# A change to a kernel

A Trainium2 kernel in raw Bass. Each change is traced through the code before it is run; then its result is given, and at the end why.

## The inputs

The reference program's inputs, by name, type and shape:

~~~text
x: float32 [32, 64, 128]
ctx_1024: float32 [32, 64, 128]
mask_Bx1x1xS2_bk0: bool [32, 1, 1, 64]
L0_xattn_Wq: float32 [128, 128]
L0_xattn_Wk: float32 [128, 128]
L0_xattn_Wv: float32 [128, 128]
L0_xattn_Wo: float32 [128, 128]
L0_ffn_router_w: float32 [16, 128]
L0_ffn_router_bias: float32 [16]
L0_ffn_up_proj: float32 [16, 128, 64]
L0_ffn_gate_proj: float32 [16, 128, 64]
L0_ffn_down_proj: float32 [16, 64, 128]
L0_ffn_sh_gate: float32 [128, 128]
L0_ffn_sh_up: float32 [128, 128]
L0_ffn_sh_down: float32 [128, 128]
~~~

## The kernel

This version passes the check below. Parts that the changes do not touch are left out, as marked.

~~~python
from contextlib import ExitStack
import numpy as np
import concourse.bass as bass
from concourse import mybir
F32 = mybir.dt.float32
F32R = mybir.dt.float32r
U8 = mybir.dt.uint8
U32 = mybir.dt.uint32
ALU = mybir.AluOpType
ACT = mybir.ActivationFunctionType
AX_X = mybir.AxisListType.X
P = 128
BATCHES, S, D = 32, 64, 128
HEADS, DK = 16, 8
TOKENS = BATCHES * S
TILES = TOKENS // P
BPT = P // S
HG = HEADS // 2
HQ = HG // 2
QROWS = HQ * DK
ROWS = BPT * QROWS
PAIRS = HEADS // 2
DV = DK + 1
PW = 32
EXPERTS, E_DIM = 16, 64
EPAIRS = EXPERTS // 2
UNITS = EPAIRS + 1
GT = 4
GROUPS = TILES // GT
GN = GT * P
SPREADS = 4
LN_EPS = 1e-5
# ... lines 33 to 38 stand in the diff
    with stack:
        def sb(name, shape, dt=F32):
            return stack.enter_context(nc.sbuf_tensor(name, shape, dt))
        def sem(name):
            return stack.enter_context(nc.semaphore(name))
        consts_sb = sb("consts_sb", [P, P + HQ + 2 * BPT + EXPERTS])
        ident_sb = consts_sb[:, 0:P]
# ... lines 46 to 52 left out
        w_moe_sb = sb("w_moe_sb", [P, W_MOE])
        w_hi = sb("w_hi", [P, W_MOE], F32R)
        w_lo = sb("w_lo", [P, W_MOE], F32R)
        x_sb = sb("x_sb", [P, TILES, D])
        q_all = sb("q_all", [P, TILES, 2, S])
        k_all = sb("k_all", [P, TILES, 2, S])
        v_all = sb("v_all", [P, TILES, BPT, PAIRS, 2, DV])
# ... lines 60 to 66 stand in the diff
        share_key = sb("share_key", [P, BATCHES])
        valid_key = sb("valid_key", [P, BATCHES])
        ones_sb = sb("ones_sb", [P, P])
# ... lines 70 to 83 left out
        neg_half = sb("neg_half", [P, GT])
        eps_sb = sb("eps_sb", [P, GT])
        pause = sb("pause", [P, 8])
        q_blk = [sb(f"q_blk{p}", [P, 2, BPT, S]) for p in range(2)]
        k_blk = [sb(f"k_blk{p}", [P, 2, HQ, S]) for p in range(2)]
        pvt_sb = sb("pvt_sb", [P, 2 * P])
        smax = [sb(f"smax{p}", [P, HEADS]) for p in range(2)]
        prob = [sb(f"prob{p}", [P, HEADS * S]) for p in range(2)]
        prob_t = [sb(f"prob_t{p}", [P, PAIRS, P]) for p in range(2)]
        inv_den = [sb(f"inv_den{p}", [P, HEADS]) for p in range(2)]
        att = [sb(f"att{p}", [P, HEADS, DK]) for p in range(2)]
        att_t = [sb(f"att_t{p}", [P, P]) for p in range(2)]
        stats2 = [sb(f"stats2_{p}", [P, 6]) for p in range(2)]
        mv2 = [sb(f"mv2_{p}", [P, 2]) for p in range(2)]
        veps2 = [sb(f"veps2_{p}", [P, 1]) for p in range(2)]
        bias2 = [sb(f"bias2_{p}", [P, 1]) for p in range(2)]
        rstd2 = [sb(f"rstd2_{p}", [P, 1]) for p in range(2)]
        xn2 = [sb(f"xn2_{p}", [P, D]) for p in range(2)]
        xt2 = [sb(f"xt2_{p}", [P, P]) for p in range(2)]
        top_v = sb("top_v", [P, TILES, 8])
        top_i = sb("top_i", [P, TILES, 8], U32)
        top_f = sb("top_f", [P, TILES, 2])
        gap = sb("gap", [P, TILES])
        half_tanh = sb("half_tanh", [P, TILES])
        w_top = sb("w_top", [P, TILES, 2])
        comb = sb("comb", [P, TILES, EXPERTS])
        comb_b = sb("comb_b", [P, TILES, EXPERTS])
        sig = [sb(f"sig{p}", [P, GN]) for p in range(2)]
        hid_u = [sb(f"hid_u{p}", [P, GN]) for p in range(2)]
        hid = [sb(f"hid{k}", [P, GN]) for k in range(2)] + [cmix_sb[1]]
        hid_hi = [sb(f"hid_hi{k}", [P, GN], F32R) for k in range(3)]
# ... lines 115 to 121 stand in the diff
        s_mask_col = sem("s_mask_col")
        s_mask_row = sem("s_mask_row")
        s_wproj = sem("s_wproj")
        s_wmoe = sem("s_wmoe")
# ... lines 126 to 152 left out
        s_q_sb = sem("s_q_sb")
        s_k = sem("s_k")
        s_k_sb = sem("s_k_sb")
        s_blk = sem("s_blk")
        s_score = [sem(f"s_score{g}") for g in range(2)]
        s_max = [sem(f"s_max{g}") for g in range(2)]
        s_sub = [sem(f"s_sub{g}") for g in range(2)]
        s_exp = [sem(f"s_exp{g}") for g in range(2)]
        s_pt = [sem(f"s_pt{h}") for h in range(2)]
        s_pt_sb = [sem(f"s_pt_sb{h}") for h in range(2)]
        s_pvt = sem("s_pvt")
        s_pvt_sb = sem("s_pvt_sb")
        s_pv = sem("s_pv")
        s_iden = sem("s_iden")
        s_att = sem("s_att")
        s_at = sem("s_at")
        s_at_sb = sem("s_at_sb")
        s_wo = sem("s_wo")
        s_x1 = sem("s_x1")
        s_stat2 = sem("s_stat2")
        s_mv2 = sem("s_mv2")
        s_veps2 = sem("s_veps2")
        s_rstd2 = sem("s_rstd2")
        s_bias2 = sem("s_bias2")
        s_xn2 = sem("s_xn2")
        s_xt2 = sem("s_xt2")
        s_xt2_hi = sem("s_xt2_hi")
        s_xt2_lo = sem("s_xt2_lo")
        s_w_hi = sem("s_w_hi")
        s_w_lo = sem("s_w_lo")
        s_logit = sem("s_logit")
# ... lines 184 to 193 stand in the diff
        s_spread = [sem(f"s_spread{k}") for k in range(SPREADS)]
        s_gate = sem("s_gate")
# ... lines 196 to 211 left out
        score_ps = [banks[5], banks[6], banks[3]]
        def score_bank(tile, g):
            return score_ps[(2 * tile + g) % 3]
        pt_ps = [banks[7], banks[0]]
        pvt_ps = banks[1][:, 0:2 * P]
        pv_ps = banks[1][:, 2 * P:]
# ... lines 218 to 229 stand in the diff
        def pipeline(eng, step):
            for t in range(LEAD + 1, TILES):
                step(t, t % 2, lambda lag: 0 <= t - lag < TILES)
        def expert_slots(eng, slot, first):
            for m in range(first, UNITS):
                slot(0, m)
            with eng.Fori(0, GROUPS - 1) as i:
                for m in range(UNITS):
                    slot(i + 1, m)
            for m in range(2):
                slot(GROUPS, m)
# ... lines 241 to 248 left out
        def hid_pieces(g, m):
            last_unit = isinstance(g, int) and (g, m) == (GROUPS, 0)
            return [slice(h * GN // 2, (h + 1) * GN // 2) for h in range(2)] if last_unit else [slice(0, GN)]
        def wait_hid(eng, g, m):
            if m == 0:
                eng.wait_ge(s_hid_u, g * UNITS + 1)
            elif m > 0:
# ... lines 256 to 273 stand in the diff
        block = stack.enter_context(nc.Block())
        @block.sync
        def _(sp):
            sp.dma_start(x_sb[:, 0:GT, :], x_view[:, 0:GT, :]).then_inc(s_x[0], 16)
            sp.dma_start(consts_sb[:, :], consts).then_inc(s_const, 16)
            for p in range(2):
                sp.dma_start(ctxt_sb[p][:, :], ctx_t[:, p * GN:(p + 1) * GN]).then_inc(s_ctxt[p], 16)
                sp.dma_start(ctx_sb[p][:, :, :], ctx_view[:, p * GT:(p + 1) * GT, :]).then_inc(s_ctx[p], 16)
                sp.dma_start(x_sb[:, (p + 1) * GT:(p + 2) * GT, :], x_view[:, (p + 1) * GT:(p + 2) * GT, :]).then_inc(s_x[p + 1], 16)
            sp.dma_start(x_sb[:, 3 * GT:, :], x_view[:, 3 * GT:, :]).then_inc(s_x[3], 16)
            for p in range(2):
                g = p + 2
                sp.wait_ge(s_ctxv, g - 1)
                sp.dma_start(ctx_sb[p][:, :, :], ctx_view[:, g * GT:(g + 1) * GT, :]).then_inc(s_ctx[p], 16)
# ... lines 288 to 302 stand in the diff
            def store_result(n):
                sp.wait_ge(s_y, n + 1)
                tiles = slice(n * GT, (n + 1) * GT) if n < GROUPS - 1 else last_half(n - (GROUPS - 1))
                sp.dma_start(out_view[:, tiles, :], x_sb[:, tiles, :]).then_inc(s_out, 16)
# ... lines 307 to 315 stand in the diff
            for n in range(GROUPS - 1, GROUPS + 1):
                store_result(n)
            sp.wait_ge(s_out, 16 * (GROUPS + 1))
        @block.gpsimd
        def _(pool):
            nc.gpsimd.memset(ones_sb[:, :], 1.0).then_inc(s_half, 1)
            nc.gpsimd.memset(neg_half[:, :], -0.5).then_inc(s_half, 1)
            nc.gpsimd.memset(eps_sb[:, :], LN_EPS).then_inc(s_half, 1)
# ... lines 324 to 370 left out
            pool.wait_ge(s_q_sb, GROUPS)
            pool.wait_ge(s_k_sb, GROUPS)
            LOW_WEIGHTS = ((0, 1, 2), (3, 4), (5, 6), (7, 8))
            def low_weights(u):
                cols = slice(u * W_UNIT, (u + 1) * W_UNIT)
# ... lines 376 to 409 stand in the diff
            act.dma_start(mrow8[:, :], mask_row.broadcast_to([P, TOKENS])).then_inc(s_mask_row, 16)
            act.dma_start(w_att_sb[:, :], w_att).then_inc(s_wproj, 16)
            def mask_row_of(g):
                nc.scalar.copy(mix_all[:, g * GT:(g + 1) * GT, :].rearrange("p t k -> p (t k)"),
                               mrow8[:, g * GN:(g + 1) * GN]).then_inc(s_mrow, 1)
# ... lines 415 to 425 left out
            def project(g, p):
# ... lines 427 to 434 left out
                else:
                    peel(step, LEAD)
                act.wait_ge(s_q, g + 1)
                nc.scalar.copy(q_all[:, g * GT:(g + 1) * GT, :, :].rearrange("p t g s -> p g t s"),
                               q_ps[:, :].rearrange("p (g t s) -> p g t s", g=2, t=GT)).then_inc(s_q_sb, 1)
                act.wait_ge(s_k, g + 1)
# ... lines 441 to 489 stand in the diff
            def silu(g, m):
                n, r = g * UNITS + m, m % 2
# ... lines 492 to 495 left out
            def high_part(g, m):
                n, k = g * UNITS + m, (m - 1) % 3
                wait_hid(act, g, m - 1)
                if exists(g, m, back=4):
# ... lines 500 to 508 stand in the diff
                    nc.scalar.copy(moe_t[:, :], moe_ps[:, :]).then_inc(s_moe_sb, 1)
                if exists(g, m):
                    silu(g, m)
# ... lines 512 to 531 stand in the diff
                nc.scalar.copy(moe_t[:, cols], moe_ps[:, cols]).then_inc(s_moe_sb, 1)
        @block.vector
        def _(dve):
            def norm1(g, p):
                dve.wait_ge(s_x[g], 16)
                for i in range(GT):
                    nc.vector.bn_stats(stats1[p][:, i, :], x_sb[:, g * GT + i, :]).then_inc(s_stat1, 1)
# ... lines 539 to 565 left out
            nc.vector.tensor_tensor(
                inv_half[:, :].rearrange("p (t b) -> p t b", b=BPT), inv_valid[:, :].rearrange("p (t b) -> p t b", b=BPT),
                half_mask_sb.rearrange("p (o b) -> p o b", o=1).broadcast_to([P, TILES, BPT]), ALU.mult).then_inc(s_ihalf, 1)
# ... lines 569 to 572 left out
            for e in range(2):
                rows = slice(e * S, (e + 1) * S)
# ... lines 575 to 647 stand in the diff
                    peel(step, LEAD)
                if g + 1 < GROUPS:
                    norm1(g + 1, 1 - p)
                dve.wait_ge(s_v, g + 1)
                for b in range(BPT):
                    rows = slice(b * S, (b + 1) * S)
                    share = share_key[rows, g * GT * BPT:(g + 1) * GT * BPT].rearrange("p (t b) -> p t b", b=BPT)
                    for e in range(2):
                        last = nc.vector.tensor_tensor(
# ... lines 657 to 688 left out
            def slot(g, m):
                if exists(g, m):
                    product(g, m)
                if exists(g, m, back=1):
                    low_part(g, m)
                if exists(g, m) and m > 0:
                    weighted(g, m)
# ... lines 696 to 716 stand in the diff
                nc.vector.tensor_tensor(rows, yt_half[h][:, 0:GN // 2].rearrange("p (t d) -> p t d", d=D), rows,
                                        ALU.add).then_inc(s_y, 1)
        @block.tensor
        def _(pe):
# ... lines 721 to 768 left out
            def values_as_rows(t):
                pe.wait_ge(s_pvt_sb, t + 1)
                for g in range(2):
                    last = nc.tensor.transpose(pv_ps[:, g * P:(g + 1) * P], pvt_sb[:, g * P:(g + 1) * P], ident_sb)
                last.then_inc(s_pv, 1)
            def attention_transposed(t, p):
                pe.wait_ge(s_att, t + 1)
                if t > 0:
                    pe.wait_ge(s_x1, t)
                nc.tensor.transpose(at_ps, att[p][:, :, :].rearrange("p h d -> p (h d)"), ident_sb).then_inc(s_at, 1)
            def output_projection(t, p):
                pe.wait_ge(s_at_sb, t + 1)
# ... lines 781 to 803 stand in the diff
                        for b in range(BPT):
                            last = nc.tensor.matmul(
# ... lines 806 to 861 stand in the diff
                project(g, g % 2, first=g == 0)
            def three_products(out, w_parts, moving_parts, start, stop):
                (wh, wl), (mh, ml) = w_parts, moving_parts
                for k, (w, moving) in enumerate(((wh, mh), (wh, ml), (wl, mh))):
                    last = nc.tensor.matmul(out, w, moving, start=start and k == 0, stop=stop and k == 2)
                return last
            def sums_as_rows():
# ... lines 869 to 879 stand in the diff
                if m == 0:
                    pe.wait_ge(s_xt2_lo, g * GT + GT)
                if isinstance(g, int):
                    pe.wait_ge(s_w_lo, m + 1)
                if exists(g, m, back=2):
                    pe.wait_ge(s_sig, n - back_to_buffer(m) + 1)
                three_products(gate_ps[r][:, :], (w_slice(w_hi, m, 0), w_slice(w_lo, m, 0)), x_parts(g),
                               True, True).then_inc(s_gate, 1)
            def up(g, m):
                n, r = g * UNITS + m, m % 2
                if exists(g, m, back=2):
                    pe.wait_ge(s_hid_u, n - back_to_buffer(m) + 1)
                three_products(up_ps[r][:, :], (w_slice(w_hi, m, 1), w_slice(w_lo, m, 1)), x_parts(g),
                               True, True).then_inc(s_up, 1)
            def x_parts(g):
                return xt2_hi[:, bass.ds(g * GN, GN)], xt2_lo[:, bass.ds(g * GN, GN)]
            def slot(g, m):
                if exists(g, m):
                    gate(g, m)
# ... lines 899 to 905 stand in the diff
                    u = (m - 2) % UNITS
                    if u == 0 and exists(g, m, back=UNITS):
                        pe.wait_ge(s_moe_sb, g)
                    for h, cols in enumerate(hid_pieces(g, m - 1)):
                        pe.wait_ge(s_hid_lo, n - 1 + h)
                        last = three_products(moe_ps[:, cols], (w_slice(w_hi, u, 2), w_slice(w_lo, u, 2)),
                                              (hid_hi[u % 3][:, cols], hid_lo[u % 3][:, cols]), u == 0,
                                              u == UNITS - 1 and cols.stop == GN)
# ... lines 914 to 939 stand in the diff
                    c = (h * GT // 2 + k) * P
                    last = nc.tensor.transpose(yt_half[h][:, k * P:(k + 1) * P], moe_t[:, c:c + P], ident_sb)
                last.then_inc(s_yt, 1)
# ... lines 943 to 950 left out
    gate = np.concatenate([a["L0_ffn_sh_gate"].T[:, None, :], pairs(a["L0_ffn_gate_proj"])], axis=1)
    up = np.concatenate([a["L0_ffn_sh_up"].T[:, None, :], pairs(a["L0_ffn_up_proj"])], axis=1)
    down = np.concatenate([a["L0_ffn_sh_down"].T[:, None, :],
                           a["L0_ffn_down_proj"].reshape(EPAIRS, P, D).transpose(1, 0, 2)], axis=1)
# ... lines 955 to 982 left out
~~~

## The check

Each version is built for the chip and then run in the instruction-level simulator with its race detector on. The run must end, and the outputs must be finite and agree with the reference within bounds. A version can fail by a data race, a semaphore race, a deadlock, NaN or inf, wrong values, a read of memory that it has not written, or a refusal by the build. The simulator fills memory that was never written with NaN and refuses most reads of bytes that still belong to an earlier tile. The race detector takes semaphore waits and drains, with what follows from them, as order. Queue order serves between TensorE's matmuls and transposes, except in the row-tile case below; on another engine it does not order a compute instruction's write after an earlier compute instruction's read, whatever the distance. It also counts as data races, when nothing orders them, two engines on one PSUM bank and 32-partition quadrant, reads included; two matmuls from different row tiles of one tiling mode into one bank and quadrant; and two Pool instructions in which different Q7 cores both read or both write the same 16 partitions, the cores being counted from each operand's start partition. A wait on an engine's compute instruction covers its earlier compute instructions. Most reads of SBUF or PSUM bytes last written under another tensor's name are refused, padding included.

## Change 1, to the kernel above

~~~diff
--- before.py
+++ after.py
@@ -33,6 +33,7 @@
 W_MOE = 3 * UNITS * P
 W_UNIT = 3 * P
 W_STEP = W_MOE // TILES
+PARTS = (slice(0, GT), slice(GT, 2 * GT), slice(2 * GT, TILES))
 SCORE_SCALE = float(DK) ** 0.5
 def build_program(nc, x, ctx_nat, ctx_t, mask_row, mask_col, w_att, w_moe, consts, out):
     stack = ExitStack()
@@ -60,7 +61,7 @@
         mix_all = sb("mix_all", [P, TILES, P])
         xt2_hi = sb("xt2_hi", [P, TOKENS], F32R)
         xt2_lo = sb("xt2_lo", [P, TOKENS], F32R)
-        comb_t = [sb(f"comb_t{h}", [P, P]) for h in range(2)]
+        comb_t = [sb(f"comb_t{h}", [(part.stop - part.start) * EXPERTS, P]) for h, part in enumerate(PARTS)]
         mrow8 = sb("mrow8", [P, TOKENS], U8)
         mcol8 = sb("mcol8", [P, TILES + BATCHES], U8)
         valid_col = sb("valid_col", [P, TILES])
@@ -115,7 +116,7 @@
         hid_lo = [sb(f"hid_lo{k}", [P, GN], F32R) for k in range(3)]
         moe_t = cmix_sb[0]
         spread = [mix_all[:, k * GT:(k + 1) * GT, :].rearrange("p t k -> p (t k)") for k in range(SPREADS)]
-        w_rows = nc.dram_tensor("w_rows", [2, EXPERTS, TILES // 2, P], F32).ap()
+        w_rows = nc.dram_tensor("w_rows", [EXPERTS, TILES, P], F32).ap()
         banks = [stack.enter_context(nc.psum_tensor(f"bank{i}", [P, GN], F32)) for i in range(8)]
         s_x = [sem(f"s_xload{g}") for g in range(GROUPS)]
         s_const = sem("s_const")
@@ -184,10 +185,10 @@
         s_top_v = sem("s_top_v")
         s_top_i = sem("s_top_i")
         s_top_f = sem("s_top_f")
-        s_route = [sem(f"s_route{h}") for h in range(2)]
+        s_route = [sem(f"s_route{h}") for h in range(len(PARTS))]
         s_tanh = sem("s_tanh")
         s_w_top = sem("s_w_top")
-        s_comb = [sem(f"s_comb{h}") for h in range(2)]
+        s_comb = [sem(f"s_comb{h}") for h in range(len(PARTS))]
         s_ct = sem("s_ct")
         s_ct_sb = sem("s_ct_sb")
         s_w_rows = sem("s_w_rows")
@@ -218,12 +219,12 @@
         at_ps, wo_ps, tail_ps = banks[2][:, 0:P], banks[2][:, P:2 * P], banks[4][:, 0:P]
         gate_ps = [banks[5], banks[7]]
         up_ps = [banks[6], banks[0]]
-        logit_ps = banks[4][:, P:P + EXPERTS]
-        ct_ps = [banks[3][:, 0:P], banks[2][:, 2 * P:3 * P]]
+        logit_ps = banks[2][:, 2 * P:2 * P + EXPERTS]
+        ct_ps = [banks[4][0:GT * EXPERTS, 2 * P:3 * P], banks[4][0:GT * EXPERTS, 2 * P:3 * P], banks[2][:, 0:P]]
         moe_ps = banks[3]
         yt_ps = banks[4]
         yt_half = [banks[4], banks[1]]
-        LEAD, TRAIL = -1, 4
+        LEAD = -1
         STEPS = 4
         def peel(step, t):
             step(t, t % 2, lambda lag: 0 <= t - lag < TILES)
@@ -256,18 +257,18 @@
                 eng.wait_ge(s_hid, g * EPAIRS + m)
             else:
                 eng.wait_ge(s_hid, g * EPAIRS + (m + 1))
-        def half_tiles(half):
-            return slice(half * TILES // 2, (half + 1) * TILES // 2)
-        def weigh_experts(ops, half):
-            tiles = half_tiles(half)
+        def weigh_experts(part):
+            tiles = PARTS[part]
             for k, dst in ((0, comb), (1, comb_b)):
-                last = ops.tensor_tensor(dst[:, tiles, :], dst[:, tiles, :],
-                                         w_top[:, tiles, k:k + 1].broadcast_to([P, TILES // 2, EXPERTS]), ALU.mult)
-            last.then_inc(s_route[half], 1)
-        def join_experts(eng, ops, half):
-            tiles = half_tiles(half)
-            eng.wait_ge(s_route[half], 1)
-            ops.tensor_tensor(comb[:, tiles, :], comb[:, tiles, :], comb_b[:, tiles, :], ALU.add).then_inc(s_comb[half], 1)
+                last = nc.gpsimd.tensor_tensor(dst[:, tiles, :], dst[:, tiles, :],
+                                               w_top[:, tiles, k:k + 1].broadcast_to([P, tiles.stop - tiles.start, EXPERTS]),
+                                               ALU.mult)
+            last.then_inc(s_route[part], 1)
+        def join_experts(pool, part):
+            tiles = PARTS[part]
+            pool.wait_ge(s_route[part], 1)
+            nc.gpsimd.tensor_tensor(comb[:, tiles, :], comb[:, tiles, :], comb_b[:, tiles, :], ALU.add)\
+                .then_inc(s_comb[part], 1)
         def w_slice(w, u, kind):
             c = (3 * u + kind) * P
             return w[:, c:c + P]
@@ -288,15 +289,15 @@
                 sp.wait_ge(s_v, g - 1)
                 sp.dma_start(ctxt_sb[p][:, :], ctx_t[:, g * GN:(g + 1) * GN]).then_inc(s_ctxt[p], 16)
             sp.dma_start(w_moe_sb[:, :], w_moe).then_inc(s_wmoe, 16)
-            def store_rows(half):
-                sp.wait_ge(s_ct_sb, half + 1)
-                sp.dma_start(w_rows[half].rearrange("e t k -> t e k"), comb_t[half][:, :]).then_inc(s_w_rows, 16)
+            def store_rows(part):
+                sp.wait_ge(s_ct_sb, part + 1)
+                sp.dma_start(w_rows[:, PARTS[part], :].rearrange("e t k -> t e k"), comb_t[part][:, :]).then_inc(s_w_rows, 16)
             def spread_weights(n):
                 g, pair = divmod(n, EPAIRS)
                 if n >= SPREADS:
                     sp.wait_ge(s_hid, n - SPREADS + 1)
                 for e in range(2):
-                    rows = w_rows[g // 2, 2 * pair + e, (g % 2) * GT:(g % 2 + 1) * GT, :]
+                    rows = w_rows[2 * pair + e, g * GT:(g + 1) * GT, :]
                     sp.dma_start(spread[n % SPREADS][e * E_DIM:(e + 1) * E_DIM, :],
                                  rows.rearrange("(o t) k -> o (t k)", o=1).broadcast_to([E_DIM, GN]))\
                         .then_inc(s_spread[n % SPREADS], 16)
@@ -307,9 +308,13 @@
             store_rows(0)
             sp.wait_ge(s_w_rows, 16)
             for n in range(GROUPS * EPAIRS):
+                if n == SPREADS:
+                    store_rows(1)
+                if n == EPAIRS:
+                    sp.wait_ge(s_w_rows, 32)
                 if n == EPAIRS + SPREADS:
-                    store_rows(1)
-                    sp.wait_ge(s_w_rows, 32)
+                    store_rows(2)
+                    sp.wait_ge(s_w_rows, 48)
                 spread_weights(n)
                 if n >= EPAIRS and n % EPAIRS == SPREADS + 1:
                     store_result(n // EPAIRS - 1)
@@ -376,34 +381,58 @@
                 pool.wait_ge(s_w_hi, min(TILES, -(-(u + 1) * W_UNIT // W_STEP)))
                 nc.gpsimd.tensor_tensor(w_lo[:, cols], w_moe_sb[:, cols], w_hi[:, cols].bitcast(F32),
                                         ALU.subtract).then_inc(s_w_lo, 1)
+            def high_weights(t):
+                cols = bass.ds(t * W_STEP, W_STEP)
+                nc.gpsimd.tensor_copy(w_hi[:, cols], w_moe_sb[:, cols]).then_inc(s_w_hi, 1)
+            def norm2(t, p):
+                pool.wait_ge(s_mv2, t + 1)
+                nc.gpsimd.tensor_tensor(veps2[p][:, :], mv2[p][:, 1:2], eps_sb[:, 0:1], ALU.add).then_inc(s_veps2, 1)
+                pool.wait_ge(s_veps2, t + 1)
+                nc.gpsimd.tensor_tensor(rstd2[p][:, :], veps2[p][:, :], neg_half[:, 0:1], ALU.pow).then_inc(s_rstd2, 1)
+                pool.wait_ge(s_rstd2, t + 1)
+                nc.gpsimd.tensor_scalar(bias2[p][:, :], mv2[p][:, 0:1], rstd2[p][:, :], -1.0, ALU.mult,
+                                        ALU.mult).then_inc(s_bias2, 1)
+            def low_tokens(t, p):
+                cols = bass.ds(t * P, P)
+                pool.wait_ge(s_xt2_hi, t + 1)
+                nc.gpsimd.tensor_tensor(xt2_lo[:, cols], xt2[p][:, :], xt2_hi[:, cols].bitcast(F32),
+                                        ALU.subtract).then_inc(s_xt2_lo, 1)
+            def weigh_part(part):
+                pool.wait_ge(s_w_top, part + 1)
+                weigh_experts(part)
+                join_experts(pool, part)
             def step(t, p, on):
                 if on(-2):
                     q_block(t + 2, p, first=False)
                 if on(2):
-                    pool.wait_ge(s_mv2, t - 1)
-                    nc.gpsimd.tensor_tensor(veps2[p][:, :], mv2[p][:, 1:2], eps_sb[:, 0:1], ALU.add).then_inc(s_veps2, 1)
-                    pool.wait_ge(s_veps2, t - 1)
-                    nc.gpsimd.tensor_tensor(rstd2[p][:, :], veps2[p][:, :], neg_half[:, 0:1],
-                                            ALU.pow).then_inc(s_rstd2, 1)
-                    pool.wait_ge(s_rstd2, t - 1)
-                    nc.gpsimd.tensor_scalar(bias2[p][:, :], mv2[p][:, 0:1], rstd2[p][:, :], -1.0, ALU.mult,
-                                            ALU.mult).then_inc(s_bias2, 1)
+                    norm2(t - 2, p)
+                if on(0):
+                    high_weights(t)
                 if on(-2):
                     k_blocks(t + 2, p)
-                elif t - (TILES - 2) < len(LOW_WEIGHTS):
-                    for u in LOW_WEIGHTS[t - (TILES - 2)]:
+                elif t == TILES - 2:
+                    for u in range(3):
                         low_weights(u)
-                if on(3):
-                    cols = bass.ds((t - 3) * P, P)
-                    pool.wait_ge(s_xt2_hi, t - 2)
-                    nc.gpsimd.tensor_tensor(xt2_lo[:, cols], xt2[1 - p][:, :], xt2_hi[:, cols].bitcast(F32),
-                                            ALU.subtract).then_inc(s_xt2_lo, 1)
+                elif t == TILES - 1:
+                    for u in range(3, 5):
+                        low_weights(u)
+                if on(4):
+                    low_tokens(t - 4, p)
+                if t in (2 * GT + 2, 3 * GT + 2):
+                    weigh_part(t // GT - 2)
+            pool.wait_ge(s_wmoe, 16)
             pipeline(pool, step)
-            for t in range(TILES, TILES + TRAIL):
-                peel(step, t)
-            pool.wait_ge(s_w_top, 2)
-            weigh_experts(nc.gpsimd, 1)
-            join_experts(pool, nc.gpsimd, 1)
+            norm2(TILES - 2, 0)
+            low_tokens(TILES - 4, 0)
+            low_weights(5)
+            low_weights(6)
+            low_tokens(TILES - 3, 1)
+            low_weights(7)
+            low_weights(8)
+            norm2(TILES - 1, 1)
+            low_tokens(TILES - 2, 0)
+            low_tokens(TILES - 1, 1)
+            weigh_part(2)
         @block.scalar
         def _(act):
             act.dma_start(mcol8[:, :], mask_col).then_inc(s_mask_col, 16)
@@ -441,49 +470,53 @@
                 nc.scalar.copy(k_all[:, g * GT:(g + 1) * GT, :, :].rearrange("p t g s -> p g t s"),
                                k_ps[:, :].rearrange("p (g t s) -> p g t s", g=2, t=GT)).then_inc(s_k_sb, 1)
             mask_ctx(0)
+            def transposed(t, p, h):
+                act.wait_ge(s_pt[h], t + 1)
+                nc.scalar.copy(prob_t[p][:, h * GT:(h + 1) * GT, :],
+                               pt_ps[h][:, :].rearrange("p (j q) -> p j q", q=P)).then_inc(s_pt_sb[h], 1)
+            def exponentials(t, p, g):
+                act.wait_ge(s_sub[g], t + 1)
+                nc.scalar.activation(prob[p][:, g * GN:(g + 1) * GN], prob[p][:, g * GN:(g + 1) * GN], ACT.Exp,
+                                     scale=SCORE_SCALE).then_inc(s_exp[g], 1)
+            def attention_to_sbuf(t, p):
+                act.wait_ge(s_at, t + 1)
+                nc.scalar.copy(att_t[p][:, :], at_ps[:, 0:P]).then_inc(s_at_sb, 1)
+            def normalized(t, p):
+                act.wait_ge(s_bias2, t + 1)
+                nc.scalar.activation(xn2[p][:, :], x_sb[:, bass.ds(t, 1), :].rearrange("p o d -> p (o d)"),
+                                     ACT.Identity, scale=rstd2[p][:, :], bias=bias2[p][:, :]).then_inc(s_xn2, 1)
+            def values_to_sbuf(t):
+                act.wait_ge(s_pvt, t + 1)
+                nc.scalar.copy(pvt_sb[:, :], pvt_ps).then_inc(s_pvt_sb, 1)
+            def tokens_to_sbuf(t, p):
+                act.wait_ge(s_xt2, t + 1)
+                cols = bass.ds(t * P, P)
+                nc.scalar.copy(xt2[p][:, :], tail_ps[:, 0:P])
+                nc.scalar.copy(xt2_hi[:, cols], tail_ps[:, 0:P]).then_inc(s_xt2_hi, 1)
             def step(t, p, on):
                 q = 1 - p
-                if isinstance(t, int) and t == TILES - 4:
-                    tanh_of(0)
+                if t in (2 * GT + 1, 3 * GT + 1):
+                    tanh_of(t // GT - 2)
                 if on(0):
-                    cols = bass.ds(t * W_STEP, W_STEP)
-                    nc.scalar.copy(w_hi[:, cols], w_moe_sb[:, cols]).then_inc(s_w_hi, 1)
-                def transposed(h):
-                    act.wait_ge(s_pt[h], t + 1)
-                    nc.scalar.copy(prob_t[p][:, h * GT:(h + 1) * GT, :],
-                                   pt_ps[h][:, :].rearrange("p (j q) -> p j q", q=P)).then_inc(s_pt_sb[h], 1)
-                def exponentials(g):
-                    act.wait_ge(s_sub[g], t + 2)
-                    nc.scalar.activation(prob[q][:, g * GN:(g + 1) * GN], prob[q][:, g * GN:(g + 1) * GN], ACT.Exp,
-                                         scale=SCORE_SCALE).then_inc(s_exp[g], 1)
+                    transposed(t, p, 0)
+                    transposed(t, p, 1)
+                if on(1):
+                    attention_to_sbuf(t - 1, q)
+                if on(2):
+                    normalized(t - 2, p)
+                if on(-1):
+                    exponentials(t + 1, q, 0)
                 if on(0):
-                    transposed(0)
+                    values_to_sbuf(t)
                 if on(3):
-                    act.wait_ge(s_xt2, t - 2)
-                    cols = bass.ds((t - 3) * P, P)
-                    nc.scalar.copy(xt2[q][:, :], tail_ps[:, 0:P])
-                    nc.scalar.copy(xt2_hi[:, cols], tail_ps[:, 0:P]).then_inc(s_xt2_hi, 1)
-                if on(0):
-                    transposed(1)
-                if on(1):
-                    act.wait_ge(s_at, t)
-                    nc.scalar.copy(att_t[q][:, :], at_ps[:, 0:P]).then_inc(s_at_sb, 1)
-                if on(2):
-                    act.wait_ge(s_bias2, t - 1)
-                    nc.scalar.activation(xn2[p][:, :], x_sb[:, bass.ds(t - 2, 1), :].rearrange("p o d -> p (o d)"),
-                                         ACT.Identity, scale=rstd2[p][:, :], bias=bias2[p][:, :]).then_inc(s_xn2, 1)
+                    tokens_to_sbuf(t - 3, q)
+                if t in (2 * GT + 3,):
+                    weights_to_sbuf(0)
                 if on(-1):
-                    exponentials(0)
-                if on(0):
-                    act.wait_ge(s_pvt, t + 1)
-                    nc.scalar.copy(pvt_sb[:, :], pvt_ps).then_inc(s_pvt_sb, 1)
-                if on(-1):
-                    exponentials(1)
-                if isinstance(t, int) and t == TILES - 1:
-                    weights_to_sbuf(0)
-            def tanh_of(half):
-                tiles = slice(half * TILES // 2, (half + 1) * TILES // 2)
-                act.wait_ge(s_top_f, (half + 1) * GROUPS // 2)
+                    exponentials(t + 1, q, 1)
+            def tanh_of(part):
+                tiles = PARTS[part]
+                act.wait_ge(s_top_f, tiles.stop // GT)
                 nc.scalar.activation(half_tanh[:, tiles], gap[:, tiles], ACT.Tanh, scale=0.5).then_inc(s_tanh, 1)
             for g in range(GROUPS):
                 project(g, g % 2)
@@ -500,9 +533,9 @@
                     act.wait_ge(s_down, n - 3)
                 for cols in hid_pieces(g, m):
                     nc.scalar.copy(hid_hi[k][:, cols], hid[k][:, cols]).then_inc(s_hid_hi, 1)
-            def weights_to_sbuf(half):
-                act.wait_ge(s_ct, half + 1)
-                nc.scalar.copy(comb_t[half][:, :], ct_ps[half]).then_inc(s_ct_sb, 1)
+            def weights_to_sbuf(part):
+                act.wait_ge(s_ct, part + 1)
+                nc.scalar.copy(comb_t[part][:, :], ct_ps[part]).then_inc(s_ct_sb, 1)
             def slot(g, m):
                 if m == 2 and exists(g, m, back=UNITS):
                     act.wait_ge(s_down, g * UNITS)
@@ -512,20 +545,33 @@
                 if exists(g, m, back=1):
                     high_part(g, m)
                 if isinstance(g, int) and (g, m) == (0, UNITS - 1):
-                    weights_to_sbuf(1)
-            act.wait_ge(s_wmoe, 16)
-            pipeline(act, step)
+                    weights_to_sbuf(2)
+            for t in range(LEAD + 1, TILES - 1):
+                peel(step, t)
+            t, p = TILES - 1, (TILES - 1) % 2
+            transposed(t, p, 0)
+            transposed(t, p, 1)
+            attention_to_sbuf(t - 1, 1 - p)
             silu(0, 0)
             silu(0, 1)
-            peel(step, TILES)
+            values_to_sbuf(t)
             high_part(0, 1)
+            tokens_to_sbuf(t - 3, 1 - p)
+            weights_to_sbuf(1)
+            normalized(t - 2, p)
             slot(0, 2)
-            peel(step, TILES + 1)
+            normalized(t - 1, 1 - p)
             slot(0, 3)
-            peel(step, TILES + 2)
+            attention_to_sbuf(t, p)
+            tokens_to_sbuf(t - 2, p)
             slot(0, 4)
-            tanh_of(1)
-            expert_slots(act, slot, 5)
+            normalized(t, p)
+            tokens_to_sbuf(t - 1, 1 - p)
+            slot(0, 5)
+            tokens_to_sbuf(t, p)
+            slot(0, 6)
+            tanh_of(2)
+            expert_slots(act, slot, 7)
             act.wait_ge(s_down, GROUPS * UNITS)
             for h in range(2):
                 cols = slice(h * GN // 2, (h + 1) * GN // 2)
@@ -575,73 +621,83 @@
                 nc.vector.tensor_copy(
                     v_all[rows, :, :, :, e, DK].rearrange("p t b j -> p (t b) j"),
                     share_key[rows, :].rearrange("p (c o) -> p c o", o=1).broadcast_to([S, BATCHES, PAIRS])).then_inc(s_vden, 1)
-            def top_two(half):
-                tiles = half_tiles(half)
-                shape = [P, TILES // 2, EXPERTS]
+            def top_two(part):
+                tiles = PARTS[part]
+                shape = [P, tiles.stop - tiles.start, EXPERTS]
                 iota_bc = iota_sb.rearrange("p (o e) -> p o e", o=1).broadcast_to(shape)
-                dve.wait_ge(s_top_f, (half + 1) * GROUPS // 2)
+                dve.wait_ge(s_top_f, tiles.stop // GT)
                 for k, dst in ((0, comb), (1, comb_b)):
                     nc.vector.tensor_tensor(dst[:, tiles, :], iota_bc, top_f[:, tiles, k:k + 1].broadcast_to(shape),
                                             ALU.is_equal)
-            def two_weights(half):
-                dve.wait_ge(s_tanh, half + 1)
+            def two_weights(part):
+                dve.wait_ge(s_tanh, part + 1)
                 for k, sign in ((0, -0.5), (1, 0.5)):
-                    last = nc.vector.tensor_scalar(w_top[:, half_tiles(half), k], half_tanh[:, half_tiles(half)], sign, 0.5,
+                    last = nc.vector.tensor_scalar(w_top[:, PARTS[part], k], half_tanh[:, PARTS[part]], sign, 0.5,
                                                    ALU.mult, ALU.add)
                 last.then_inc(s_w_top, 1)
+            def residual(t, p):
+                x1 = x_sb[:, t, :]
+                dve.wait_ge(s_wo, t + 1)
+                nc.vector.tensor_tensor(x1, x1, wo_ps[:, 0:D], ALU.add).then_inc(s_x1, 1)
+            def moments2(t, p):
+                dve.wait_ge(s_x1, t + 1)
+                nc.vector.memset(pause[:, 4 + p:5 + p], 0.0)
+                nc.vector.bn_stats(stats2[p][:, :], x_sb[:, t, :]).then_inc(s_stat2, 1)
+            def mean_and_variance(t, p):
+                dve.wait_ge(s_stat2, t + 1)
+                nc.vector.memset(pause[:, 6 + p:7 + p], 0.0)
+                nc.vector.bn_aggr(mv2[p][:, :], stats2[p][:, :]).then_inc(s_mv2, 1)
+            def largest(t):
+                dve.wait_ge(s_logit, t + 1)
+                nc.vector.max(top_v[:, t, :], logit_ps).then_inc(s_top_v, 1)
+            def largest_index(t, p):
+                dve.wait_ge(s_top_v, t + 1)
+                nc.vector.memset(pause[:, 2 + p:3 + p], 0.0)
+                nc.vector.max_index(top_i[:, t, :], top_v[:, t, :], logit_ps).then_inc(s_top_i, 1)
+                if t % GT == GT - 1:
+                    tiles = slice(t + 1 - GT, t + 1)
+                    nc.vector.tensor_tensor(gap[:, tiles], top_v[:, tiles, 1], top_v[:, tiles, 0], ALU.subtract)
+                    dve.wait_ge(s_top_i, t + 1)
+                    nc.vector.tensor_copy(top_f[:, tiles, :], top_i[:, tiles, 0:2]).then_inc(s_top_f, 1)
+            def attention(t, p):
+                pv = pv_ps.rearrange("p (j w) -> p j w", w=PW)[:, :, 0:2 * DV].rearrange("p j (e d) -> p j e d", e=2)
+                dve.wait_ge(s_pv, t + 1)
+                nc.vector.reciprocal(inv_den[p][:, :].rearrange("p (j e) -> p j e", e=2), pv[:, :, :, DK]).then_inc(s_iden, 1)
+                dve.wait_ge(s_iden, t + 1)
+                nc.vector.tensor_tensor(
+                    att[p][:, :, :].rearrange("p (j e) d -> p j e d", e=2), pv[:, :, :, 0:DK],
+                    inv_den[p][:, :].rearrange("p (j e o) -> p j e o", e=2, o=1).broadcast_to([P, PAIRS, 2, DK]),
+                    ALU.mult).then_inc(s_att, 1)
+            def below_maximum(t, p, g):
+                score = score_bank(t, g)[:, :].rearrange("p (h s) -> p h s", s=S)
+                dve.wait_ge(s_score[g], t + 1)
+                nc.vector.tensor_reduce(smax[p][:, g * HG:(g + 1) * HG], score, AX_X, ALU.max).then_inc(s_max[g], 1)
+                dve.wait_ge(s_max[g], t + 1)
+                nc.vector.tensor_tensor(
+                    prob[p][:, g * GN:(g + 1) * GN].rearrange("p (h s) -> p h s", s=S), score,
+                    smax[p][:, g * HG:(g + 1) * HG].rearrange("p (h o) -> p h o", o=1).broadcast_to([P, HG, S]),
+                    ALU.subtract).then_inc(s_sub[g], 1)
             def step(t, p, on):
                 q = 1 - p
                 if on(2):
-                    x1 = x_sb[:, bass.ds(t - 2, 1), :].rearrange("p o d -> p (o d)")
-                    dve.wait_ge(s_wo, t - 1)
-                    nc.vector.tensor_tensor(x1, x1, wo_ps[:, 0:D], ALU.add).then_inc(s_x1, 1)
-                if on(4):
-                    dve.wait_ge(s_logit, t - 3)
-                    nc.vector.max(top_v[:, t - 4, :], logit_ps).then_inc(s_top_v, 1)
+                    residual(t - 2, p)
+                if on(5):
+                    largest(t - 5)
                 if on(2):
-                    dve.wait_ge(s_x1, t - 1)
-                    nc.vector.memset(pause[:, 4 + p:5 + p], 0.0)
-                    nc.vector.bn_stats(stats2[p][:, :], x1).then_inc(s_stat2, 1)
-                if on(4):
-                    dve.wait_ge(s_top_v, t - 3)
-                    nc.vector.memset(pause[:, 2 + q:3 + q], 0.0)
-                    nc.vector.max_index(top_i[:, t - 4, :], top_v[:, t - 4, :], logit_ps).then_inc(s_top_i, 1)
+                    moments2(t - 2, p)
+                if on(5):
+                    largest_index(t - 5, q)
                 if on(2):
-                    dve.wait_ge(s_stat2, t - 1)
-                    nc.vector.memset(pause[:, 6 + p:7 + p], 0.0)
-                    nc.vector.bn_aggr(mv2[p][:, :], stats2[p][:, :]).then_inc(s_mv2, 1)
-                if on(4) and (t - 3) % GT == 0:
-                    tiles = slice(t - 3 - GT, t - 3)
-                    nc.vector.tensor_tensor(gap[:, tiles], top_v[:, tiles, 1], top_v[:, tiles, 0], ALU.subtract)
-                    dve.wait_ge(s_top_i, t - 3)
-                    nc.vector.tensor_copy(top_f[:, tiles, :], top_i[:, tiles, 0:2]).then_inc(s_top_f, 1)
+                    mean_and_variance(t - 2, p)
                 if on(1):
-                    pv = pv_ps.rearrange("p (j w) -> p j w", w=PW)[:, :, 0:2 * DV].rearrange("p j (e d) -> p j e d", e=2)
-                    dve.wait_ge(s_pv, t)
-                    nc.vector.reciprocal(inv_den[q][:, :].rearrange("p (j e) -> p j e", e=2), pv[:, :, :, DK]).then_inc(s_iden, 1)
-                    dve.wait_ge(s_iden, t)
-                    nc.vector.tensor_tensor(
-                        att[q][:, :, :].rearrange("p (j e) d -> p j e d", e=2), pv[:, :, :, 0:DK],
-                        inv_den[q][:, :].rearrange("p (j e o) -> p j e o", e=2, o=1).broadcast_to([P, PAIRS, 2, DK]),
-                        ALU.mult).then_inc(s_att, 1)
+                    attention(t - 1, q)
                 if on(-1):
-                    for g in range(2):
-                        score = score_bank(t + 1, g)[:, :].rearrange("p (h s) -> p h s", s=S)
-                        dve.wait_ge(s_score[g], t + 2)
-                        nc.vector.tensor_reduce(smax[q][:, g * HG:(g + 1) * HG], score, AX_X, ALU.max).then_inc(s_max[g], 1)
-                        dve.wait_ge(s_max[g], t + 2)
-                        nc.vector.tensor_tensor(
-                            prob[q][:, g * GN:(g + 1) * GN].rearrange("p (h s) -> p h s", s=S), score,
-                            smax[q][:, g * HG:(g + 1) * HG].rearrange("p (h o) -> p h o", o=1).broadcast_to([P, HG, S]),
-                            ALU.subtract).then_inc(s_sub[g], 1)
-                if isinstance(t, int) and t == TILES - 4:
-                    top_two(0)
-                if isinstance(t, int) and t == TILES - 3:
-                    two_weights(0)
-                if isinstance(t, int) and t == TILES - 2:
-                    dve.wait_ge(s_w_top, 1)
-                    weigh_experts(nc.vector, 0)
-                    join_experts(dve, nc.vector, 0)
+                    below_maximum(t + 1, q, 0)
+                    below_maximum(t + 1, q, 1)
+                if t in (2 * GT, 3 * GT):
+                    top_two(t // GT - 2)
+                if t in (2 * GT + 1, 3 * GT + 1):
+                    two_weights(t // GT - 2)
             for g in range(GROUPS):
                 p = g % 2
                 if g == GROUPS - 1:
@@ -696,21 +752,36 @@
                 if m == 3 and exists(g, m, back=UNITS):
                     result(g - 1)
             pipeline(dve, step)
-            peel(step, TILES)
+            t, p = TILES - 1, (TILES - 1) % 2
             product(0, 0)
+            residual(t - 1, 1 - p)
+            largest(t - 4)
+            moments2(t - 1, 1 - p)
+            largest_index(t - 4, p)
+            mean_and_variance(t - 1, 1 - p)
             product(0, 1)
-            peel(step, TILES + 1)
             low_part(0, 1)
             weighted(0, 1)
+            attention(t, p)
             slot(0, 2)
-            peel(step, TILES + 2)
+            largest(t - 3)
+            largest_index(t - 3, 1 - p)
             slot(0, 3)
-            peel(step, TILES + 3)
+            largest(t - 2)
+            largest_index(t - 2, p)
+            residual(t, p)
+            moments2(t, p)
+            mean_and_variance(t, p)
             slot(0, 4)
+            largest(t - 1)
+            largest_index(t - 1, 1 - p)
             slot(0, 5)
-            top_two(1)
-            two_weights(1)
-            expert_slots(dve, slot, 6)
+            largest(t)
+            largest_index(t, p)
+            slot(0, 6)
+            top_two(2)
+            two_weights(2)
+            expert_slots(dve, slot, 7)
             for h in range(2):
                 rows = x_sb[:, last_half(h), :]
                 dve.wait_ge(s_yt, GROUPS + h)
@@ -781,23 +852,24 @@
                 nc.tensor.matmul(wo_ps, att_t[p][:, :], wo_sb, start=True, stop=True).then_inc(s_wo, 1)
             def norm_transposed(t, p):
                 pe.wait_ge(s_xn2, t + 1)
-                if not (isinstance(t, int) and t < 1):
+                if t > 0:
+                    pe.wait_ge(s_xt2_hi, t)
+                nc.tensor.transpose(tail_ps, xn2[p][:, :], ident_sb).then_inc(s_xt2, 1)
+            def router(t, p, summed):
+                pe.wait_ge(s_xt2_hi, t + 1)
+                pe.wait_ge(s_x1, summed)
+                if t > 0:
                     pe.wait_ge(s_top_i, t)
-                nc.tensor.transpose(tail_ps, xn2[p][:, :], ident_sb).then_inc(s_xt2, 1)
-            def router(t, p):
-                pe.wait_ge(s_xt2_hi, t + 1)
                 nc.tensor.matmul(logit_ps, ones_sb[:, :], bias_row_sb, start=True, stop=False)
                 nc.tensor.matmul(logit_ps, xt2[p][:, :], wr_sb, start=False, stop=True).then_inc(s_logit, 1)
-            def step(t, p, on):
-                q = 1 - p
-                once = isinstance(t, int)
-                def transposes(h):
-                    pe.wait_ge(s_exp[h], t + 1)
-                    for j in range(GT):
-                        c = (h * GT + j) * P
-                        last = nc.tensor.transpose(pt_ps[h][:, j * P:(j + 1) * P], prob[p][:, c:c + P], ident_sb)
-                    last.then_inc(s_pt[h], 1)
-                def values(h):
+            def transposes(t, p, h):
+                pe.wait_ge(s_exp[h], t + 1)
+                for j in range(GT):
+                    c = (h * GT + j) * P
+                    last = nc.tensor.transpose(pt_ps[h][:, j * P:(j + 1) * P], prob[p][:, c:c + P], ident_sb)
+                last.then_inc(s_pt[h], 1)
+            def values(t, p):
+                for h in range(2):
                     pe.wait_ge(s_pt_sb[h], t + 1)
                     for c in range(GT):
                         j = h * GT + c
@@ -806,56 +878,51 @@
                                 pvt_ps[c * PW:c * PW + 2 * DV, h * P + b * S:h * P + (b + 1) * S],
                                 v_all[:, t, b, j, :, :].rearrange("p e d -> p (e d)"),
                                 prob_t[p][:, j, b * S:(b + 1) * S], start=True, stop=True, tile_position=(0, c * PW))
-                    return last
-                def scores():
-                    for j in range(2):
-                        for g in range(2):
-                            freed = 2 * (t + 1) + g - 3
-                            if j == 0 and freed >= 0:
-                                pe.wait_ge(s_sub[freed % 2], freed // 2 + 1)
-                            rows = slice(g * ROWS, (g + 1) * ROWS)
-                            last = nc.tensor.matmul(score_bank(t + 1, g)[:, j * HQ * S:(j + 1) * HQ * S],
-                                                    q_blk[q][rows, j, :, :].rearrange("p b s -> p (b s)"),
-                                                    k_blk[q][rows, j, :, :].rearrange("p h s -> p (h s)"),
-                                                    start=True, stop=True, tile_position=(g * ROWS, 0))
-                            if j == 1:
-                                last.then_inc(s_score[g], 1)
-                if on(-1):
-                    pe.wait_ge(s_blk, t + 2)
-                    if t == 0:
-                        pe.wait_ge(s_q_sb, GROUPS)
-                    scores()
-                else:
-                    pe.wait_ge(s_sub[0], TILES)
-                    gate(0, 0)
-                if on(0):
-                    transposes(0)
+                last.then_inc(s_pvt, 1)
+            def scores(t, p):
+                for j in range(2):
+                    for g in range(2):
+                        freed = 2 * t + g - 3
+                        if j == 0 and freed >= 0:
+                            pe.wait_ge(s_sub[freed % 2], freed // 2 + 1)
+                        rows = slice(g * ROWS, (g + 1) * ROWS)
+                        last = nc.tensor.matmul(score_bank(t, g)[:, j * HQ * S:(j + 1) * HQ * S],
+                                                q_blk[p][rows, j, :, :].rearrange("p b s -> p (b s)"),
+                                                k_blk[p][rows, j, :, :].rearrange("p h s -> p (h s)"),
+                                                start=True, stop=True, tile_position=(g * ROWS, 0))
+                        if j == 1:
+                            last.then_inc(s_score[g], 1)
+            def step(t, p, on):
+                q = 1 - p
+                pe.wait_ge(s_blk, t + 2)
+                if t == 0:
+                    pe.wait_ge(s_q_sb, GROUPS)
+                scores(t + 1, q)
                 if on(1):
-                    if once and t == 1:
+                    if t == 1:
                         pe.wait_ge(s_v_sb, GROUPS)
                     values_as_rows(t - 1)
+                if on(0):
+                    transposes(t, p, 0)
+                    transposes(t, p, 1)
+                if on(4):
+                    router(t - 4, p, t - 1)
+                if t == 2 * GT + 3:
+                    weights_as_rows(0)
                 if on(3):
                     norm_transposed(t - 3, q)
-                if not on(-1):
-                    pe.wait_ge(s_sub[1], TILES)
-                    up(0, 0)
-                if on(0):
-                    transposes(1)
                 if on(1):
                     attention_transposed(t - 1, q)
-                if on(3):
-                    router(t - 3, q)
-                if on(1):
-                    output_projection(t - 1, q)
                 if on(0):
                     if t == 0:
                         pe.wait_ge(s_vden, 2)
                     if t % GT == 0:
                         pe.wait_ge(s_v_sb, t // GT + 1)
-                    values(0)
-                    values(1).then_inc(s_pvt, 1)
-                if once and t == TILES - 1:
-                    weights_as_rows(0)
+                    values(t, p)
+                if on(1):
+                    output_projection(t - 1, q)
+                if t == 2 * GT + 3:
+                    pe.wait_ge(s_ct_sb, 1)
             for g in range(GROUPS):
                 if g == GROUPS - 1:
                     peel(step, LEAD)
@@ -869,11 +936,11 @@
                 for k in range(GT):
                     last = nc.tensor.transpose(yt_ps[:, k * P:(k + 1) * P], moe_t[:, k * P:(k + 1) * P], ident_sb)
                 last.then_inc(s_yt, 1)
-            def weights_as_rows(half):
-                pe.wait_ge(s_comb[half], 1)
-                if half == 1:
+            def weights_as_rows(part):
+                pe.wait_ge(s_comb[part], 1)
+                if part == 2:
                     pe.wait_ge(s_x1, TILES)
-                nc.tensor.transpose(ct_ps[half], comb[:, half_tiles(half), :].rearrange("p t e -> p (t e)"),
+                nc.tensor.transpose(ct_ps[part], comb[:, PARTS[part], :].rearrange("p t e -> p (t e)"),
                                     ident_sb).then_inc(s_ct, 1)
             def gate(g, m):
                 n, r = g * UNITS + m, m % 2
@@ -899,7 +966,8 @@
                     up(g, m)
                 down(g, m)
                 if isinstance(g, int) and (g, m) == (0, UNITS - 1):
-                    weights_as_rows(1)
+                    pe.wait_ge(s_top_i, TILES)
+                    weights_as_rows(2)
             def down(g, m):
                 n = g * UNITS + m
                 if exists(g, m, back=2):
@@ -914,26 +982,52 @@
                     last.then_inc(s_down, 1)
                     if u == 0 and exists(g, m, back=UNITS):
                         sums_as_rows()
-            pipeline(pe, step)
+            for t in range(LEAD + 1, TILES - 1):
+                peel(step, t)
+            t, p = TILES - 1, (TILES - 1) % 2
+            pe.wait_ge(s_sub[0], TILES)
+            gate(0, 0)
+            transposes(t, p, 0)
+            values_as_rows(t - 1)
+            pe.wait_ge(s_sub[1], TILES)
+            up(0, 0)
+            router(t - 4, p, t - 1)
+            transposes(t, p, 1)
+            weights_as_rows(1)
+            norm_transposed(t - 3, 1 - p)
+            attention_transposed(t - 1, 1 - p)
+            pe.wait_ge(s_pt_sb[0], TILES)
             gate(0, 1)
-            values_as_rows(TILES - 1)
-            norm_transposed(TILES - 3, 1)
+            values(t, p)
             up(0, 1)
-            attention_transposed(TILES - 1, 1)
-            router(TILES - 3, 1)
-            output_projection(TILES - 1, 1)
+            output_projection(t - 1, 1 - p)
             gate(0, 2)
-            norm_transposed(TILES - 2, 0)
             up(0, 2)
-            router(TILES - 2, 0)
-            pe.wait_ge(s_ct_sb, 1)
+            values_as_rows(t)
             down(0, 2)
             gate(0, 3)
-            norm_transposed(TILES - 1, 1)
+            router(t - 3, 1 - p, t)
             up(0, 3)
+            pe.wait_ge(s_ct_sb, 2)
+            norm_transposed(t - 2, p)
+            attention_transposed(t, p)
             down(0, 3)
-            router(TILES - 1, 1)
-            expert_slots(pe, slot, 4)
+            gate(0, 4)
+            router(t - 2, p, t)
+            output_projection(t, p)
+            up(0, 4)
+            norm_transposed(t - 1, 1 - p)
+            down(0, 4)
+            gate(0, 5)
+            router(t - 1, 1 - p, TILES)
+            up(0, 5)
+            norm_transposed(t, p)
+            down(0, 5)
+            gate(0, 6)
+            router(t, p, TILES)
+            up(0, 6)
+            down(0, 6)
+            expert_slots(pe, slot, 7)
             for h in range(2):
                 pe.wait_ge(s_moe_sb, GROUPS + h)
                 for k in range(GT // 2):
~~~

### Trace

1. The diff in order.
- `PARTS` splits the tiles into 0:4, 4:8 and 8:16. `comb_t` becomes three buffers of 64, 64 and 128 rows. `w_rows` becomes [16, 16, 128].
- `s_route` and `s_comb` get three entries.
- `logit_ps` moves from bank 4 to bank 2, columns 256:272. `ct_ps` is now bank 4 rows 0:64 (twice) and bank 2 columns 0:128.
- Expert weighting runs on Pool only, by part.
- SP stores three row parts and waits for `s_w_rows` 16, 32 and 48.
- Pool takes over the `w_hi` copies, and `low_tokens` moves one step later. Its tail is written out by hand.
- The ACT step is reordered, with a hand-written tail.
- The DVE step is split into functions, the router maximum moves to lag 5, and the tail is hand-written.
- PE: `router` moves to lag 4 and takes an `s_x1` bound, `norm_transposed` waits for `s_xt2_hi`, and the tail is hand-written.

2. Shapes. Part 0 transposes comb [128, 4*16=64] into [64, 128], and part 2 gives 8*16=128 rows. `comb_t` row t*16+e matches `"e t k -> t e k"`. The reader `w_rows[2 * pair + e, g * GT:(g + 1) * GT, :]` picks four tiles of one expert. Group 0 needs part 0, group 1 part 1, groups 2 and 3 part 2. The waits 32 at n=8 and 48 at n=12 come before n=8 and n=16, and each store is the only one counted at its wait. This closes.

3. Does SP deadlock at n=4 on `s_ct_sb` 2? ACT reaches `weights_to_sbuf(1)` after `high_part(0, 1)`, which needs only unit 0 of `hid`. Spreads 0 to 3 are already issued. At n=12, `s_ct_sb` 3 comes from ACT slot (0,8), which needs weighted unit 7 and spread 6. These are issued earlier, so no cycle appears.

4. `w_hi` on Pool. W_STEP is 3456/16=216. At t=14 there are 15 increments, and u=2 needs ceil(1152/216)=6. At t=15, u=4 needs 9. After the loop there are 16, and u=8 needs 16. PE waits `s_w_lo, m + 1`, and Pool waited for `s_w_hi` before that subtraction, so both weight parts are covered. `pool.wait_ge(s_wmoe, 16)` precedes the first read.

5. Routing counts. DVE `largest_index(3)` runs at t=8 and `top_two(0)` follows, waiting for `s_top_f` 1. Tanh is at 9, `two_weights(0)` at 9, Pool weighting at 10, PE transpose at 11. The second part runs at 12, 13, 13, 14 and in the tail. `13 // 4 - 2` is 1, which agrees.

6. Is `xt2[p]` overwritten while Pool still reads it? In the steady state ACT `tokens_to_sbuf(t)` follows `normalized(t+1)`, which waits for Pool `norm2(t+1)`, issued one step after `low_tokens(t-2)`. The tail puts `tokens_to_sbuf(12)` before `normalized(13)`. There `s_xt2` 13 follows PE `weights_as_rows(1)`, which waited for `s_comb[1]`, raised at the end of Pool step 14 after `low_tokens(10)`. `tokens_to_sbuf(13)` follows `normalized(14)`, and 14 and 15 follow `normalized(15)`. Closed.

7. `mv2`, `stats2`, `rstd2` and `bias2` are reused with period 2. DVE `residual(t)` waits for `s_wo`, which follows ACT `attention_to_sbuf(t)`, issued after `normalized(t-2)`. In the tail `attention_to_sbuf(15)` comes after `normalized(14)`. Closed. `xn2` closes because PE `norm_transposed(t-2)` precedes `output_projection(t)` in the tail too.

8. Bank 4. At PE step 11 `weights_as_rows(0)` follows `router(7)`, which waited for `s_xt2_hi` 8. ACT reads the ct columns after `tokens_to_sbuf(8)`, so after `norm_transposed(8)`. `pe.wait_ge(s_ct_sb, 1)` holds back `norm_transposed(9)`. In the tail `pe.wait_ge(s_ct_sb, 2)` guards `norm_transposed(13)`. Closed.

9. Bank 2, steady state. It now holds at, wo and logit. PE step t issues `router(t-4)`, `attention_transposed(t-1)`, `output_projection(t-1)`. Can DVE read logit(t-4) while the last two write? DVE step t+1 runs `residual(t-1)` first, whose `dve.wait_ge(s_wo, t)` covers both writes, and only then `largest(t-4)`. The next PE write, `router(t-3)`, waits for `s_top_i` t-3 and `s_x1` t. ACT's at read is covered by `s_at_sb`. The steady state is ordered, and it depends on `residual` preceding `largest` on DVE.

10. Bank 2, tail, with t=15. DVE issues `attention(15)`, `slot(0, 2)`, `largest(12)`, `largest_index(12)`, `slot(0, 3)`, `largest(13)`, `largest_index(13)`, and only then `residual(15)`. PE issues `router(12)`, `up(0, 3)`, the `s_ct_sb` 2 wait, `norm_transposed(13)`, `attention_transposed(15)`, `down(0, 3)`, `gate(0, 4)`, `router(13)`, `output_projection(15)`. The order that step 9 relied on is reversed here.

11. `output_projection(15)` against `largest(13)`. The DVE side is `dve.wait_ge(s_logit, t + 1)` with 14, then `nc.vector.max(top_v[:, t, :], logit_ps)`. The PE side is `pe.wait_ge(s_at_sb, t + 1)` with 16, then the matmul into `wo_ps`, directly after the router matmul that raises `s_logit` to 14. Is `s_at_sb` 16 tied to the DVE read? ACT raises it after `s_at` 16, from `attention_transposed(15)`, issued before `router(13)`. In fact `router(13)` waits for `s_xt2_hi` 14, which ACT raises after that copy, so `s_at_sb` is already 16. Nothing holds the matmul for `largest(13)` or `largest_index(13)`. In the other direction DVE waits for `s_wo` 16 only in the later `residual(15)`. The two are unordered.

12. `attention_transposed(15)` against `largest(12)` and `largest_index(12)`. PE waits for `s_att` 16, raised before DVE `slot(0, 2)`, and `s_x1` 15. Its earlier waits are `s_xn2` 14 and `s_ct_sb` 2. `up(0, 3)` waits for some `s_hid_u`; `back_to_buffer` is left out, but unit 3's own product needs this up, and units up to 2 precede `largest(12)` on DVE. DVE waits only for `s_logit` 13, raised earlier. The first `s_top_i` 13 wait is in `router(13)`, after the transpose. Also unordered.

13. The columns are disjoint (0:128 and 128:256 against 256:272), but the Trainium skill's PSUM page says two engines on the same bank and quadrant collide even at disjoint columns. All of these operands span 128 partitions. The logits formerly lay in bank 4, so the move brought in this sharing.

14. Later places: `router(14)` and `router(15)` wait for `s_x1` 16 and the matching `s_top_i`. `weights_as_rows(2)` waits for `s_top_i` 16 and `s_x1` 16. These close.

15. Weighing: no deadlock, shape or unwritten-read fault appeared. The forecast is a PSUM bank race in bank 2 in the hand-written tail, first at `attention_transposed(15)` beside `largest(12)`, or at `output_projection(15)` beside `largest(13)`. Both pairs lack order on every schedule.

Verdict before the run: it fails with a data race (chance of passing: 5 in 100).

### Result

The version failed with a data race.

~~~text
PsumBankConflict: PSUM bank conflict (core 0): DVE READ(bank2) and the earlier PE WRITE(bank2) both use PSUM bank 2, partitions 0-31, and nothing orders them: the earlier instruction is PE instruction #707 and engine DVE is only synchronized with PE instructions through #702.
Prior Instruction I-2721 :  PE Matmult wait:S[s_x1]>=15 out=[dt.float32@bank2_set:[[512, 128], [1, 128]]] in=[dt.float32@consts_sb_set:[[152, 128], [1, 128]], dt.float32@att1_set:[[128, 128], [1, 128]]] start_tensor_calc=True stop_tensor_calc=True is_transpose=True tile_size=(128, 128) tile_position=(0, 0)  update:S[s_at]++1
Current Instruction I-1479 : DVE Max wait:S[s_logit]>=13 out=[dt.float32@top_v_set+96:[[128, 128], [1, 8]]] in=[dt.float32@bank2_set+256:[[512, 128], [1, 16]]]  update:S[s_top_v]++1
~~~

## Trying a fix

Steps 10 to 12 found this. PE #707, waiting for `s_x1` 15, is `attention_transposed(15)`; the DVE Max waiting for `s_logit` 13 is `largest(12)`. Two tail waits are missing: `s_top_i` 13 before that transpose, and `s_top_i` 14 before `output_projection(15)`, which step 11 shows unordered against `largest(13)`.

~~~diff
--- before.py
+++ after.py
@@ -1011,8 +1011,10 @@
             pe.wait_ge(s_ct_sb, 2)
             norm_transposed(t - 2, p)
+            pe.wait_ge(s_top_i, t - 2)
             attention_transposed(t, p)
             down(0, 3)
             gate(0, 4)
             router(t - 2, p, t)
+            pe.wait_ge(s_top_i, t - 1)
             output_projection(t, p)
             up(0, 4)
~~~

Each wait counts the `largest_index` that ends the logit reads, and covers the earlier `largest`. The new risk is a deadlock. DVE reaches 13 after `slot(0, 2)` and `router(12)`, and 14 after `slot(0, 3)` and `router(13)`; the PE, ACT and Pool work these need appears to be issued before the new waits. The left-out slot helpers, and a second fault hidden later in the tail, remain the main doubts. Chance of passing: 82 in 100.

The patched version passed the check.

The pass confirms that both waits can be met and leave no race that the check sees; the patched version was not run on a chip. It is a cure and keeps the change. It gives up the overlap of the transpose with the tile 12 logit reads and of `output_projection(15)` with those of tile 13. No run tested either wait alone, so the need for the second rests on the code.

## Why change 1 failed

The deciding rule is on the Trainium skill's PSUM page: two engines may not use one bank and quadrant at once, even at disjoint columns. Before the change `logit_ps` lay in bank 4, so the attention writes to bank 2 needed no order against the logit reads. On a chip an overlap in time raises `PSUM_COLLISION` and mostly gives the reader wrong data. This kernel on a chip: not run.

The trace in hindsight. The forecast was right. Steps 10 and 12 decided it, and step 13 gave the bank rule; all three hold. The list of earlier waits in step 12 is incomplete: `norm_transposed(13)` also waits for `s_xt2_hi` 13, which orders nothing against `largest(12)`. That step leaned on the left-out `back_to_buffer`, and the message settles the doubt, since it finds no order between the two. The pair of step 11 is named by no message. The code leaves it unordered in the failing version, and the patched version orders it by the wait for `s_top_i` 14. The pass also agrees with the closings of steps 2 to 8 as far as the check sees.

To carry over. When a result moves into a PSUM bank that other results share and a loop's tail is written out by hand, check in the tail each wait that the loop's issue order supplied, pairing each engine's reads and writes of the bank with those of the other engines in the same quadrants, at any column.
